# A change to a kernel

A Trainium2 kernel in raw Bass. Each change is traced through the code before it is run; then its result is given, and at the end why.

## The inputs

From the reference program:

~~~python
kernel_name = 'mk_decoder_preln_d1_seqx_r8_5bb291'
~~~

The reference program's inputs, by name, type and shape:

~~~text
x: float32 [8, 256, 128]
ctx_1024: float32 [8, 256, 128]
L0_attn_norm_w: float32 [128]
L0_attn_Wq: float32 [128, 1024]
L0_attn_Wkv: float32 [128, 2048]
L0_attn_Wout: float32 [1024, 128]
L0_attn_Wg: float32 [128, 16]
L0_ffn_Wg: float32 [128, 12]
L0_ffn_Wup: float32 [12, 128, 512]
L0_ffn_bup: float32 [12, 512]
L0_ffn_Wdown: float32 [12, 512, 128]
L0_ffn_bdown: float32 [12, 128]
~~~

## The kernel

This version passes the check below. Parts that the changes do not touch are left out, as marked.

~~~python
from contextlib import ExitStack
import numpy as np
import concourse.bass as bass
from concourse import mybir
F32 = mybir.dt.float32
BF16 = mybir.dt.bfloat16
I32 = mybir.dt.int32
ALU = mybir.AluOpType
ACT = mybir.ActivationFunctionType
AX = mybir.AxisListType
P = 128
B, S, D = 8, 256, 128
T = S // P
NT = B * T
H, DH = 16, 64
PAIRS = H // 2
VW = DH + 1
BLOCKS = 3
RH, RD = 16, 8
HALF = RH * RD * RD // 2
E, HID, TOPK = 12, 512, 3
HC = HID // P
CHUNK = 512
SCALE = DH ** -0.5
NEG = -3.0e38
FOUND = 3.0e38
LN_EPS = 1e-5
RMS_EPS = float(np.finfo(np.float32).eps)
MAGIC = float(0x5F3759DF)
MAX8 = 8
LGW = E + MAX8
def retention_tables():
    half = RD // 2
# ... lines 34 to 40 left out
    sign = np.tile([-1.0, 1.0], half)
# ... lines 42 to 47 left out
def bc(ap, dim, n):
    shape = list(ap.shape)
    return ap.unsqueeze(dim).broadcast_to(shape[:dim] + [n] + shape[dim:])
def decoder(nc, x, ctx, norm_w, wq, wkv, wout, wg, f_wg, f_wup, f_bup, f_wdown, f_bdown, tables, out):
    with ExitStack() as stack:
        def sb(name, shape, dt=F32):
            return stack.enter_context(nc.sbuf_tensor(name, shape, dt))
        def bank(name):
            return stack.enter_context(nc.psum_tensor(name, [P, 512], F32))
        def sem(name):
            return stack.enter_context(nc.semaphore(name))
# ... lines 59 to 96 left out
        pT = sb("pT", [P, 2, 2, BLOCKS * P])
# ... lines 98 to 100 left out
        oT = sb("oT", [P, PAIRS, T, P])
        x1b = sb("x1b", [P, T, D])
        x2b = sb("x2b", [P, T, D])
# ... lines 104 to 109 left out
        ctx_b = sb("ctx_b", [P, T, D])
        kq1 = sb("kq1", [P, T, D])
        kq2 = sb("kq2", [P, T, D])
        kt = sb("kt", [P, T, D])
        qt = sb("qt", [P, T, D])
        kv = sb("kv", [P, T, 2, HALF])
        prod = sb("prod", [P, HALF])
        ret = sb("ret", [P, T, D])
        lg = sb("lg", [P, T, LGW])
        top = sb("top", [P, T, MAX8])
        pick = sb("pick", [P, T, MAX8])
        rep = sb("rep", [P, T, LGW])
        hit = sb("hit", [P, T, E])
# ... lines 123 to 135 left out
        zb = bank("zb")
        tb = [bank("tb_a"), bank("tb_b")]
        ob = bank("ob")
        xb = bank("xb")
        pair_bank = [s1, [zb, ob]]
        ld_x, ld_w, ld_wo, ld_c, ld_ctx, stored = (
            sem(n) for n in ("ld_x", "ld_w", "ld_wo", "ld_c", "ld_ctx", "stored"))
        ld_e = [sem("ld_e_even"), sem("ld_e_odd")]
        consts = sem("consts")
        consts_v = sem("consts_v")
        pw_T, pw_A, aw_T, aw_A = sem("pw_T"), sem("pw_A"), sem("aw_T"), sem("aw_A")
        stat1 = sem("stat1")
        pe_S, pe_T, pe_PV, pe_OT, pe_Z, pe_XT, pe_G, pe_V, pe_OUT, pe_RET, pe_XN, pe_LG = (
            sem(n) for n in ("pe_S", "pe_T", "pe_PV", "pe_OT", "pe_Z", "pe_XT", "pe_G", "pe_V", "pe_OUT",
                             "pe_RET", "pe_XN", "pe_LG"))
        v_nm, v_PT, v_norm, v_oT, v_V, v_x1, v_xn2, v_ret, v_x2, v_xn3, v_lg, v_dl, v_cw, v_xrn, v_chain = (
            sem(n) for n in ("v_nm", "v_PT", "v_norm", "v_oT", "v_V", "v_x1", "v_xn2", "v_ret", "v_x2", "v_xn3",
                             "v_lg", "v_dl", "v_cw", "v_xrn", "v_chain"))
        a_P, a_z, a_PT, a_V, a_xT, a_ge, a_xn3T, a_el = (
            sem(n) for n in ("a_P", "a_z", "a_PT", "a_V", "a_xT", "a_ge", "a_xn3T", "a_el"))
        p_kv, p_q, p_keep, p_chain = (sem(n) for n in ("p_kv", "p_q", "p_keep", "p_chain"))
        f_bias, f_cT, f_cs, f_b, f_acc, f_up, f_gelu, f_dn, f_sum = (
            sem(n) for n in ("f_bias", "f_cT", "f_cs", "f_b", "f_acc", "f_up", "f_gelu", "f_dn", "f_sum"))
        def at(b, per, k):
            if isinstance(b, tuple):
                return b[0] * per + (b[1] * per + k)
            return b * per + k
        def wait(eng, s, value):
            if not isinstance(value, int) or value > 0:
                eng.wait_ge(s, value)
        def back(b):
            return (b[0], b[1] - 1) if isinstance(b, tuple) else b - 1
        def tile_of(b, t):
            return (b[0] * T + (b[1] * T + t)) if isinstance(b, tuple) else b * T + t
        def lagged(cur, prev, s, lag):
            b = cur if s >= lag else prev
            if b is None:
                return None
            return b, (s - lag) % PAIRS
        block = stack.enter_context(nc.Block())
        @block.sync
        def _(sp):
            sp.dma_start(x_all[:, :, :], x.rearrange("b (t p) d -> p (b t) d", p=P)).then_inc(ld_x, 16)
            sp.dma_start(wq_sb[:, :], wq).then_inc(ld_w, 16)
            sp.dma_start(wkv_sb[:, :], wkv).then_inc(ld_w, 16)
            sp.dma_start(normw_sb[:, :], norm_w.rearrange("(p a) -> p a", a=1)).then_inc(ld_c, 16)
            sp.dma_start(tab[:, :, :, :], tables).then_inc(ld_c, 16)
            sp.dma_start(wg_sb[:, :], wg).then_inc(ld_c, 16)
            sp.dma_start(ctx_b[:, :, :], ctx[0].rearrange("(t p) d -> p t d", p=P)).then_inc(ld_ctx, 16)
            sp.dma_start(wout_sb[:, :, :], wout.rearrange("(c p) d -> p c d", p=P)).then_inc(ld_wo, 16)
            sp.dma_start(fwg_sb[:, :], f_wg).then_inc(ld_wo, 16)
            sp.dma_start(bdown_sb[:, :], f_bdown).then_inc(ld_wo, 16)
            sp.dma_start(bup_rows[:, :], f_bup.rearrange("e (c p) -> (e c) p", p=P)).then_inc(ld_wo, 16)
            for e in range(2):
                sp.dma_start(wup_sb[:, e, :], f_wup[e]).then_inc(ld_e[e], 16)
                sp.dma_start(wdn_sb[:, e, :, :], f_wdown[e].rearrange("(c p) d -> p c d", p=P)).then_inc(ld_e[e], 16)
            ctx_v = ctx.rearrange("b (t p) d -> b p t d", p=P)
            with sp.Fori(0, B - 1) as i:
                sp.wait_ge(p_kv, i + 1)
                sp.dma_start(ctx_b[:, :, :], ctx_v[bass.ds(i + 1, 1)].rearrange("a p t d -> p (a t) d")).then_inc(ld_ctx, 16)
            up_v = f_wup
            dn_v = f_wdown.rearrange("e (c p) d -> e p c d", p=P)
            with sp.Fori(0, E // 2 - 1) as i:
                for e in range(2):
                    sp.wait_ge(f_dn, i * (2 * NT) + (e + 1) * NT)
                    sp.dma_start(wup_sb[:, e, :], up_v[bass.ds(i * 2 + (e + 2), 1)].rearrange("a p n -> p (a n)")).then_inc(ld_e[e], 16)
                    sp.dma_start(wdn_sb[:, e, :, :], dn_v[bass.ds(i * 2 + (e + 2), 1)].rearrange("a p c d -> p (a c) d")).then_inc(ld_e[e], 16)
            sp.wait_ge(f_sum, E * NT)
            sp.dma_start(out.rearrange("b (t p) d -> p (b t) d", p=P), x_all[:, :, :]).then_inc(stored, 16)
            sp.wait_ge(stored, 16)
        @block.gpsimd
        def _(pool):
            pool.memset(ident[:, :], 0.0).then_inc(p_chain, 1)
            pool.memset(ident16[:, :], 0.0).then_inc(p_chain, 1)
            pool.memset(mask16[:, :, :], 0.0).then_inc(p_chain, 1)
            pool.memset(tri[:, :], 1.0).then_inc(p_chain, 1)
            pool.wait_ge(p_chain, 4)
            for m in (ident, ident16):
                pool.affine_select(out=m[:, :], in_=m[:, :], compare_op=ALU.not_equal, fill=1.0, base=0,
                                   pattern=[[-1, P]], channel_multiplier=1).then_inc(consts, 1)
            pool.affine_select(out=mask16[:, :, :], in_=mask16[:, :, :], compare_op=ALU.is_ge, fill=NEG, base=0,
                               pattern=[[0, 2], [-1, P]], channel_multiplier=1).then_inc(consts, 1)
            pool.affine_select(out=tri[:, :], in_=tri[:, :], compare_op=ALU.is_ge, fill=0.0, base=0,
                               pattern=[[1, P]], channel_multiplier=-1).then_inc(consts, 1)
            pool.wait_ge(ld_c, 48)
            LINKS = 3 + 1 + 3
            BASE = 4
            def rotate(b, link0, src, dst, which):
                c, s = tab[:, 2 * which], tab[:, 2 * which + 1]
                def pairs(a):
                    return a.rearrange("p t (n two) -> p t n two", two=2)
                pool.tensor_tensor(kq1[:, :, :], src[:, :, :], c, ALU.mult).then_inc(p_chain, 1)
                for a, o in ((0, 1), (1, 0)):
                    pool.tensor_tensor(pairs(kq2[:, :, :])[:, :, :, a], pairs(src[:, :, :])[:, :, :, o],
                                       pairs(s)[:, :, :, a], ALU.mult).then_inc(p_chain, 1)
                pool.wait_ge(p_chain, at(b, LINKS, BASE + link0 + 3))
                return pool.tensor_tensor(dst[:, :, :], kq1[:, :, :], kq2[:, :, :], ALU.add)
            def outer(b):
                pool.wait_ge(ld_ctx, at(b, 16, 16))
                wait(pool, pe_RET, at(b, 4, 0))
                rotate(b, 0, ctx_b, kt, 1).then_inc(p_chain, 1)
                pool.wait_ge(p_chain, at(b, LINKS, BASE + 4))
                for t in range(T):
                    k = kt[:, t, :].rearrange("p (h d) -> p h d", h=RH)
                    v = ctx_b[:, t, :].rearrange("p (h e) -> p h e", h=RH)
                    o = kv[:, t, :, :].rearrange("p a (h d e) -> p (a h) d e", d=RD, e=RD)
                    ins = pool.tensor_tensor(o, bc(k, 3, RD), bc(v, 2, RD), ALU.mult)
                ins.then_inc(p_kv, 1)
            def queries(b):
                pool.wait_ge(v_xn2, at(b, 1, 1))
                rotate(b, 4, xn2, qt, 0).then_inc(p_q, 1)
            def keep(b):
                pool.wait_ge(v_x2, at(b, 1, 1))
                pool.tensor_copy(x_all[:, bass.ds(tile_of(b, 0), T), :], x2b[:, :, :])
                pool.wait_ge(a_xn3T, at(b, 1, 1))
                pool.tensor_copy(xn3T_all[:, bass.ds(tile_of(b, 0) * P, S)], xn3T[:, :])
                pool.wait_ge(v_cw, at(b, 1, 1))
                pool.tensor_copy(cw_all[:, bass.ds(tile_of(b, 0), T), :], cwb[:, :, :]).then_inc(p_keep, 1)
            outer(0)
            with pool.Fori(0, B - 1) as i:
                queries((i, 0))
                outer((i, 1))
                keep((i, 0))
            queries(B - 1)
            keep(B - 1)
        @block.scalar
        def _(act):
            for s in range(PAIRS):
                act.wait_ge(pw_T, s + 1)
                act.activation(wT[:, s % 2, :, :].rearrange("p a d -> p (a d)"), tb[s % 2][:, 0:2 * P], ACT.Copy).then_inc(aw_T, 1)
                act.wait_ge(pw_A, s + 1)
                for h in range(2):
                    ins = act.activation(a_sb[:, 2 * s + h, :], pair_bank[s % 2][h][:, 0:P], ACT.Copy)
                ins.then_inc(aw_A, 1)
            act.wait_ge(pw_A, PAIRS + 1)
            act.activation(bup_sb[:, :, :].rearrange("p e c -> p (e c)"), s0[:, 0:E * HC], ACT.Copy).then_inc(aw_A, 1)
            act.wait_ge(ld_c, 48)
            def xT_out(b):
                act.wait_ge(pe_XT, at(b, 1, 1))
                act.activation(xT[:, :], zb[:, 0:S], ACT.Copy, scale=normw_sb[:, 0:1]).then_inc(a_xT, 1)
            def z_out(b, s):
                act.wait_ge(pe_Z, at(b, PAIRS, s + 1))
                act.activation(z_sb[:, :, :].rearrange("p h j -> p (h j)"), zb[:, :], ACT.Copy).then_inc(a_z, 1)
            def probs(b, s):
                act.wait_ge(v_nm, at(b, PAIRS, s + 1))
                w = s % 2
                for h in range(2):
                    act.activation(p_sb[:, w, h, 0:P], s0[:, h * P:(h + 1) * P], ACT.Exp,
                                   bias=nmx[:, w, 0, h:h + 1], scale=SCALE)
                    ins = act.activation(p_sb[:, w, h, P:3 * P], s1[w][:, h * S:(h + 1) * S], ACT.Exp,
                                         bias=nmx[:, w, 1, h:h + 1], scale=SCALE)
                ins.then_inc(a_P, 1)
            def pT_out(b, s):
                act.wait_ge(pe_T, at(b, PAIRS, s + 1))
                act.activation(pT[:, s % 2, 1, :], tb[1][:, 0:BLOCKS * P], ACT.Copy).then_inc(a_PT, 1)
            def v_out(b, n, src, t, half):
                act.wait_ge(pe_V, at(b, 4, n))
                act.activation(v_sb[:, t, half * 8:half * 8 + 8, 0:DH], src[:, :].rearrange("p (h d) -> p h d", h=8), ACT.Copy).then_inc(a_V, 1)
            def step(cur, prev, nxt, s):
                if cur is not None and nxt is not None and s == PAIRS - 1:
                    xT_out(nxt)
                if (w := lagged(cur, prev, s, 1)) and (cur is not None or s < 1):
                    pT_out(*w)
                if cur is not None:
                    probs(cur, s)
                    if s + 1 < PAIRS:
                        z_out(cur, s + 1)
                    elif nxt is not None:
                        z_out(nxt, 0)
                    if s == 0:
                        act.wait_ge(pe_G, at(cur, 1, 1))
                        act.activation(gexp[:, :, :].rearrange("p t h -> p (t h)"), xb[:, 32:32 + T * H], ACT.Exp, scale=-1.0).then_inc(a_ge, 1)
                    if s == 1:
                        v_out(cur, 1, xb, 0, 0)
                        v_out(cur, 4, tb[1], 1, 0)
                if prev is not None:
                    if s == 6:
                        act.wait_ge(pe_XN, at(prev, 1, 1))
                        wait(act, p_keep, at(prev, 1, 0))
                        act.activation(xn3T[:, :], xb[:, 0:S], ACT.Copy).then_inc(a_xn3T, 1)
                    if s == 7:
                        act.wait_ge(v_dl, at(prev, 1, 1))
                        act.activation(el[:, :, :], dl[:, :, :], ACT.Exp).then_inc(a_el, 1)
            xT_out(0)
            z_out(0, 0)
# ... lines 321 to 330 left out
            with act.Fori(0, E // 2) as i:
                for e in range(2):
                    act.activation(bup_now[:, e, :], bup_sb[:, bass.ds(i * 2 + e, 1), :].rearrange("p a c -> p (a c)"), ACT.Copy).then_inc(f_bias, 1)
                    act.wait_ge(f_bias, i * 2 + (e + 1))
                    for c in range(NT * P // CHUNK):
# ... lines 336 to 341 left out
        def _(pe):
# ... lines 343 to 362 left out
            pe.transpose(s0[:, 0:E * HC], bup_rows[:, :], ident[0:E * HC, 0:E * HC]).then_inc(pw_A, 1)
            pe.wait_ge(aw_A, PAIRS + 1)
            def x_T(b):
                pe.wait_ge(v_xrn, at(b, 1, 1))
                if b != 0:
                    pe.wait_ge(a_z, at(back(b), PAIRS, PAIRS))
                    pe.wait_ge(v_oT, at(back(b), PAIRS, PAIRS - 4))
                for t in range(T):
                    ins = pe.transpose(zb[:, t * P:(t + 1) * P], xrn[:, t, :], ident[:, :])
                ins.then_inc(pe_XT, 1)
            def z_of(b, s, turned):
                wait(pe, v_oT, turned)
                if s == 0:
                    pe.wait_ge(a_xT, at(b, 1, 1))
                wait(pe, a_z, at(b, PAIRS, s))
                if s == 3:
                    pe.wait_ge(v_V, at(b, 2, 1))
                for h in range(2):
                    ins = pe.matmul(zb[:, h * S:(h + 1) * S], a_sb[:, 2 * s + h, :], xT[:, :], start=True, stop=True)
                ins.then_inc(pe_Z, 1)
            def scores(b, s):
                pe.wait_ge(a_z, at(b, PAIRS, s + 1))
                wait(pe, a_P, at(b, PAIRS, s - 1))
                w = s % 2
                zz = z_sb[:, :, :]
                s1v = s1[w][:, :].rearrange("p (h j) -> p h j", h=2)
                s0v = s0[:, 0:S].rearrange("p (h j) -> p h j", h=2)
                pe.matmul(s1v, xT[:, P:2 * P], zz, start=True, stop=False, skip_group_check=True)
                pe.matmul(s1v[:, :, P:2 * P], ident16[:, :], mask16[:, :, :], start=False, stop=True, skip_group_check=True)
                wait(pe, a_P, at(b, PAIRS, s))
                pe.matmul(s0v, xT[:, 0:P], zz[:, :, 0:P], start=True, stop=False, skip_group_check=True)
                pe.matmul(s0v, ident16[:, :], mask16[:, :, :], start=False, stop=True, skip_group_check=True).then_inc(pe_S, 1)
            def turn(b, s):
                pe.wait_ge(a_P, at(b, PAIRS, s + 1))
                wait(pe, v_PT, at(b, PAIRS, s))
                wait(pe, a_PT, at(b, PAIRS, s))
                if s == 1:
                    pe.wait_ge(v_V, at(b, 2, 2))
                    pe.wait_ge(a_V, at(b, 2, 2))
                for h in range(2):
                    for k in range(BLOCKS):
                        ins = pe.transpose(tb[h][:, k * P:(k + 1) * P], p_sb[:, s % 2, h, k * P:(k + 1) * P], ident[:, :])
                ins.then_inc(pe_T, 1)
            def weigh(b, s):
                pe.wait_ge(v_PT, at(b, PAIRS, s + 1))
                pe.wait_ge(a_PT, at(b, PAIRS, s + 1))
                wait(pe, v_norm, at(b, PAIRS, s))
                if s == 0:
                    pe.wait_ge(v_V, at(b, 2, 2))
                    pe.wait_ge(a_V, at(b, 2, 2))
                for h in range(2):
                    for qt_, blocks in ((0, (0,)), (1, (1, 2))):
                        for n, k in enumerate(blocks):
                            c = (qt_ * 2 + h) * VW
                            ins = pe.matmul(ob[:, c:c + VW], pT[:, s % 2, h, k * P:(k + 1) * P],
                                            v_sb[:, n, 2 * s + h, :], start=(n == 0), stop=(n == len(blocks) - 1))
                ins.then_inc(pe_PV, 1)
            def o_turn(b, s, z_out_of):
                pe.wait_ge(v_norm, at(b, PAIRS, s + 1))
                wait(pe, a_z, z_out_of)
                wait(pe, v_oT, at(b, PAIRS, s))
                for t in range(T):
                    ins = pe.transpose(zb[:, t * P:(t + 1) * P], o_sb[:, s % 2, t, :], ident[:, :])
                ins.then_inc(pe_OT, 1)
            def gates(b, prev):
                if prev is not None:
                    pe.wait_ge(v_nm, at(b, PAIRS, 1))
                for t in range(T):
                    ins = pe.matmul(xb[:, 32 + t * H:32 + (t + 1) * H], xT[:, t * P:(t + 1) * P], wg_sb[:, :], start=True, stop=True)
                ins.then_inc(pe_G, 1)
            def values(b, prev):
                pe.wait_ge(a_ge, at(b, 1, 1))
                plan = ((xb, 0, 0), (zb, 1, 1), (tb[0], 0, 1), (tb[1], 1, 0))
                for n, (dst, t, half) in enumerate(plan):
                    if n == 1:
                        pe.wait_ge(a_z, at(b, PAIRS, 3))
                        if prev is not None:
                            pe.wait_ge(v_oT, at(prev, PAIRS, 7))
                    if n == 2:
                        pe.wait_ge(v_PT, at(b, PAIRS, 1))
                        pe.wait_ge(a_PT, at(b, PAIRS, 1))
                    o = H * DH + half * 512
                    pe.matmul(dst[:, :], xT[:, t * P:(t + 1) * P], wkv_sb[:, o:o + 512], start=True, stop=True).then_inc(pe_V, 1)
            def project(b):
                pe.wait_ge(v_oT, at(b, PAIRS, PAIRS))
                for t in range(T):
                    for s in range(PAIRS):
                        ins = pe.matmul(xb[:, t * P:(t + 1) * P], oT[:, s, t, :], wout_sb[:, s, :], start=(s == 0), stop=(s == PAIRS - 1))
                ins.then_inc(pe_OUT, 1)
            def state(b, t, half):
                n = 2 * t + half
                if n == 0:
                    pe.wait_ge(v_x1, at(b, 1, 1))
                    pe.wait_ge(p_kv, at(b, 1, 1))
                else:
                    pe.wait_ge(v_ret, at(b, 4, n))
                if t:
                    pe.matmul(xb[:, :], ones[:, :], kv[:, 0, half, :], start=True, stop=False)
                pe.matmul(xb[:, :], tri[:, :], kv[:, t, half, :], start=(t == 0), stop=True).then_inc(pe_RET, 1)
            def ffn_in(b):
                pe.wait_ge(v_xn3, at(b, 1, 1))
                pe.wait_ge(v_ret, at(b, 4, 4))
                for t in range(T):
                    ins = pe.transpose(xb[:, t * P:(t + 1) * P], xn3[:, t, :], ident[:, :])
                ins.then_inc(pe_XN, 1)
            def logits(b):
                pe.wait_ge(a_xn3T, at(b, 1, 1))
                for t in range(T):
                    ins = pe.matmul(xb[:, t * E:(t + 1) * E], xn3T[:, t * P:(t + 1) * P], fwg_sb[:, :], start=True, stop=True)
                ins.then_inc(pe_LG, 1)
# ... lines 473 to 519 left out
            for s in range(PAIRS):
                step(None, B - 1, None, s)
            pe.wait_ge(p_keep, B)
            for n in range(NT):
                if n >= 2:
# ... lines 525 to 527 left out
                if n >= 2:
                    pe.wait_ge(f_acc, n - 1)
                pe.matmul(tb[n % 2][:, 0:P], cwT[:, n % 2, :], bdown_sb[:, :], start=True, stop=True).then_inc(f_b, 1)
            pe.wait_ge(f_acc, NT)
            nch = NT * P // CHUNK
            ups = s1 + tb
            downs = [zb, ob]
            with pe.Fori(0, E // 2) as i:
                for e in range(2):
                    pe.wait_ge(ld_e[e], i * 32 + 32)
                    for c in range(nch):
                        g = e * nch + c
                        def up(c, g):
                            for n in range(HC):
                                if isinstance(g, int):
                                    pe.wait_ge(f_gelu, i * (2 * nch * HC) + ((g - 1) * HC + n + 1)) if g > 0 else None
                                pe.matmul(ups[n][:, :], wup_sb[:, e, n * P:(n + 1) * P],
                                          xn3T_all[:, c * CHUNK:(c + 1) * CHUNK], start=True, stop=True).then_inc(f_up, 1)
# ... lines 546 to 559 left out
        def _(dve):
            dve.memset(ones[:, :], 1.0).then_inc(consts_v, 1)
            dve.memset(v_sb[:, :, :, DH:VW], 1.0).then_inc(consts_v, 1)
            dve.memset(lg[:, :, E:LGW], NEG).then_inc(consts_v, 1)
            dve.memset(pick[:, :, TOPK:MAX8], NEG).then_inc(consts_v, 1)
            def rsqrt(link, out_, val, n):
                y, a, t = nwy[:, 0:n], nwa[:, 0:n], nwt[:, 0:n]
                link(dve.tensor_single_scalar(t.bitcast(I32), val.bitcast(I32), 1, ALU.logical_shift_right))
                link(dve.tensor_scalar(y.bitcast(I32), t.bitcast(I32), -1.0, MAGIC, ALU.mult, ALU.add))
                for k in range(4):
                    link(dve.scalar_tensor_tensor(a, y, -0.5, y, ALU.mult, ALU.mult))
                    link(dve.scalar_tensor_tensor(t, a, 1.0, val, ALU.mult, ALU.mult))
                    link(dve.scalar_tensor_tensor(y if k < 3 else out_, t, 1.5, y, ALU.add, ALU.mult))
            n1 = [0]
            def link1(ins):
                n1[0] += 1
                ins.then_inc(stat1, 1)
                dve.wait_ge(stat1, n1[0])
            dve.wait_ge(ld_x, 16)
# ... lines 579 to 583 left out
            link1(ins)
            link1(dve.tensor_scalar(r_ln[:, :], mv[:, :, 1], LN_EPS, None, ALU.add))
            rsqrt(link1, r_ln[:, :], r_ln[:, :], NT)
            link1(dve.tensor_tensor(ms[:, :], r_ln[:, :], r_ln[:, :], ALU.mult))
            link1(dve.tensor_tensor(rs1[:, :], ms[:, :], mv[:, :, 1], ALU.mult))
            link1(dve.tensor_scalar(ms[:, :], rs1[:, :], RMS_EPS, None, ALU.add))
            rsqrt(link1, ms[:, :], ms[:, :], NT)
            link1(dve.tensor_tensor(rs1[:, :], ms[:, :], r_ln[:, :], ALU.mult))
            FIRST, CHAIN = 22, 71
            seen = [0]
            def chain(b):
                def link(ins, carry=False):
                    seen[0] += 1
                    ins.then_inc(v_chain, 1)
                    count = seen[0] if b == 0 else at(back(b), CHAIN, FIRST + seen[0])
                    dve.wait_ge(v_chain, count)
                    if carry:
                        dve.memset(spare[:, :], 0.0)
                return link
            def norm_in(b):
                wait(dve, pe_XT, at(b, 1, 0))
                for t in range(T):
                    n = tile_of(b, t)
                    ins = dve.tensor_scalar(xrn[:, t, :], x_all[:, bass.ds(n, 1), :].rearrange("p a d -> p (a d)"),
                                            mv[:, bass.ds(n, 1), 0], rs1[:, bass.ds(n, 1)], ALU.subtract, ALU.mult)
                ins.then_inc(v_xrn, 1)
            def maxima(b, s, link):
                dve.wait_ge(pe_S, at(b, PAIRS, s + 1))
                w = s % 2
                dve.tensor_reduce(mx[:, w, 0, :], s0[:, 0:S].rearrange("p (h j) -> p h j", h=2), AX.X, ALU.max)
                link(dve.tensor_reduce(mx[:, w, 1, :], s1[w][:, :].rearrange("p (h j) -> p h j", h=2), AX.X, ALU.max))
                dve.tensor_scalar(nmx[:, w, :, :], mx[:, w, :, :], -SCALE, None, ALU.mult).then_inc(v_nm, 1)
            def pT_out(b, s):
                dve.wait_ge(pe_T, at(b, PAIRS, s + 1))
                dve.tensor_copy(pT[:, s % 2, 0, :], tb[0][:, 0:BLOCKS * P]).then_inc(v_PT, 1)
            def normalise(b, s, link):
                if s == 0:
                    dve.wait_ge(a_ge, at(b, 1, 1))
                    link(dve.tensor_scalar(gate1[:, :, :], gexp[:, :, :], 1.0, None, ALU.add))
                    link(dve.reciprocal(gate[:, :, :], gate1[:, :, :]))
                dve.wait_ge(pe_PV, at(b, PAIRS, s + 1))
                o = ob[:, 0:4 * VW].rearrange("p (t h v) -> p t h v", t=T, h=2)
                link(dve.reciprocal(rr[:, :, :], o[:, :, :, DH]))
                link(dve.tensor_tensor(rg[:, :, :], rr[:, :, :], gate[:, :, 2 * s:2 * s + 2], ALU.mult))
                dve.tensor_tensor(o_sb[:, s % 2, :, :].rearrange("p t (h v) -> p t h v", h=2), o[:, :, :, 0:DH],
                                  bc(rg[:, :, :], 3, DH), ALU.mult).then_inc(v_norm, 1)
            def oT_out(b, s):
                dve.wait_ge(pe_OT, at(b, PAIRS, s + 1))
                dve.tensor_copy(oT[:, s, :, :].rearrange("p t i -> p (t i)"), zb[:, 0:S]).then_inc(v_oT, 1)
            def v_out(b, n, src, t, half):
                dve.wait_ge(pe_V, at(b, 4, n))
                dve.tensor_copy(v_sb[:, t, half * 8:half * 8 + 8, 0:DH], src[:, :].rearrange("p (h d) -> p h d", h=8)).then_inc(v_V, 1)
            def layernorm(link, src, dst):
                for t in range(T):
                    ins = dve.bn_stats(bst[:, t, :], src[:, t, :])
                link(ins, carry=True)
                for t in range(T):
                    ins = dve.bn_aggr(bmv[:, t, :], bst[:, t, :])
                link(ins)
                link(dve.tensor_scalar(brs[:, :], bmv[:, :, 1], LN_EPS, None, ALU.add))
                rsqrt(link, brs[:, :], brs[:, :], T)
                for t in range(T):
                    ins = dve.tensor_scalar(dst[:, t, :], src[:, t, :], bmv[:, t, 0:1], brs[:, t:t + 1], ALU.subtract, ALU.mult)
                return ins
            def first_residual(b, link):
                dve.wait_ge(pe_OUT, at(b, 1, 1))
                ins = dve.tensor_tensor(x1b[:, :, :], x_all[:, bass.ds(tile_of(b, 0), T), :],
                                        xb[:, 0:S].rearrange("p (t d) -> p t d", t=T), ALU.add)
                ins.then_inc(v_x1, 1)
                dve.wait_ge(v_x1, at(b, 1, 1))
                layernorm(link, x1b, xn2).then_inc(v_xn2, 1)
            def read_state(b, t, half, link):
                dve.wait_ge(pe_RET, at(b, 4, 2 * t + half + 1))
                if t == 0 and half == 0:
                    dve.wait_ge(p_q, at(b, 1, 1))
                q = qt[:, t, half * 64:(half + 1) * 64].rearrange("p (h d) -> p h d", h=8)
                dve.tensor_tensor(prod[:, :].rearrange("p (h e d) -> p h e d", h=8, e=RD),
                                  xb[:, :].rearrange("p (h d e) -> p h e d", h=8, d=RD),
                                  bc(q, 2, RD), ALU.mult).then_inc(v_ret, 1)
                dve.wait_ge(v_ret, at(b, 4, 2 * t + half + 1))
                link(dve.tensor_reduce(ret[:, t, half * 64:(half + 1) * 64], prod[:, :].rearrange("p (n d) -> p n d", d=RD), AX.X, ALU.add))
            def second_residual(b, link):
                wait(dve, p_keep, at(b, 1, 0))
                dve.tensor_tensor(x2b[:, :, :], x1b[:, :, :], ret[:, :, :], ALU.add).then_inc(v_x2, 1)
                dve.wait_ge(v_x2, at(b, 1, 1))
                layernorm(link, x2b, xn3).then_inc(v_xn3, 1)
            def route_a(b, link):
                dve.wait_ge(pe_LG, at(b, 1, 1))
                dve.tensor_copy(lg[:, :, 0:E], xb[:, 0:T * E].rearrange("p (t e) -> p t e", t=T)).then_inc(v_lg, 1)
                dve.wait_ge(consts_v, 4)
                dve.wait_ge(v_lg, at(b, 1, 1))
                for t in range(T):
                    ins = dve.max(top[:, t, :], lg[:, t, :])
                link(ins)
                dve.tensor_tensor(dl[:, :, :], lg[:, :, 0:E], bc(top[:, :, 0], 2, E), ALU.subtract).then_inc(v_dl, 1)
                link(dve.tensor_copy(pick[:, :, 0:TOPK], top[:, :, 0:TOPK]), carry=True)
                for t in range(T):
                    ins = dve.match_replace(rep[:, t, :], pick[:, t, :], lg[:, t, :], FOUND)
                link(ins)
                link(dve.tensor_single_scalar(hit[:, :, :], rep[:, :, 0:E], FOUND, ALU.is_equal))
            def route_b(b, link):
                dve.wait_ge(a_el, at(b, 1, 1))
                wait(dve, p_keep, at(b, 1, 0))
                link(dve.tensor_tensor(hit[:, :, :], hit[:, :, :], el[:, :, :], ALU.mult))
                link(dve.tensor_reduce(es[:, :], hit[:, :, :], AX.X, ALU.add))
                link(dve.reciprocal(er[:, :], es[:, :]))
                dve.tensor_tensor(cwb[:, :, :], hit[:, :, :], bc(er[:, :], 2, E), ALU.mult).then_inc(v_cw, 1)
            def step(cur, prev, s):
                link = chain(cur if cur is not None else prev + 1)
                if cur is not None:
                    maxima(cur, s, link)
                if prev is not None and s == 7:
                    route_a(prev, link)
                if (w := lagged(cur, prev, s, 1)) and (cur is not None or s < 1):
                    pT_out(*w)
                if (w := lagged(cur, prev, s, 2)) and (cur is not None or s < 2):
                    normalise(*w, link)
                if (w := lagged(cur, prev, s, 3)) and (cur is not None or s < 3):
                    oT_out(*w)
                if cur is not None and s == 1:
                    v_out(cur, 2, zb, 1, 1)
                    v_out(cur, 3, tb[0], 0, 1)
                if prev is not None:
                    if s == 3:
                        first_residual(prev, link)
                    if s in (4, 5):
                        read_state(prev, s - 4, 0, link)
                        read_state(prev, s - 4, 1, link)
                    if s == 5:
                        second_residual(prev, link)
                    if s == 7:
                        route_b(prev, link)
            def batch(cur, prev, nxt):
                seen[0] = 0
                for s in range(PAIRS):
                    step(cur, prev, s)
                    if s == 6 and nxt is not None:
                        norm_in(nxt)
                assert cur is None or seen[0] == (FIRST if prev is None else CHAIN), seen
            norm_in(0)
            batch(0, None, 1)
# ... lines 725 to 727 left out
            batch(None, B - 1, None)
            dve.wait_ge(p_keep, B)
            for n in range(NT):
                dve.wait_ge(f_cT, n + 1)
# ... lines 732 to 734 left out
                dve.wait_ge(f_b, n + 1)
                dve.tensor_tensor(x_all[:, n, :], x_all[:, n, :], tb[n % 2][:, 0:P], ALU.add).then_inc(f_acc, 1)
            dve.wait_ge(f_acc, NT)
            with dve.Fori(0, E // 2) as i:
                for e in range(2):
                    for c in range(NT * P // CHUNK):
                        g = e * 4 + c
                        for t in range(CHUNK // P):
# ... lines 743 to 748 left out
                            dve.scalar_tensor_tensor(x_all[:, n, :], (zb, ob)[c % 2][:, t * P:(t + 1) * P],
                                                     cw_all[:, n, bass.ds(i * 2 + e, 1)], x_all[:, n, :],
                                                     ALU.mult, ALU.add).then_inc(f_sum, 1)
                dve.wait_ge(f_sum, i * (2 * NT) + 2 * NT)
_INS = ['x', 'ctx_1024', 'L0_attn_norm_w', 'L0_attn_Wq', 'L0_attn_Wkv', 'L0_attn_Wout', 'L0_attn_Wg', 'L0_ffn_Wg',
        'L0_ffn_Wup', 'L0_ffn_bup', 'L0_ffn_Wdown', 'L0_ffn_bdown']
def kernel(**inputs):
# ... lines 756 to 762 left out
    for name, a in arrays.items():
        args.append(nc.dram_tensor(name, a.shape, mybir.dt.from_np(a.dtype), kind="ExternalInput").ap())
    args.append(nc.dram_tensor("out_0", (B, S, D), F32, kind="ExternalOutput").ap())
# ... lines 766 to 769 left out
~~~

## The check

Each version is built for the chip and then run in the instruction-level simulator with its race detector on. The run must end, and the outputs must be finite and agree with the reference within bounds. A version can fail by a data race, a semaphore race, a deadlock, NaN or inf, wrong values, a read of memory that it has not written, or a refusal by the build. The simulator fills memory that was never written with NaN and refuses most reads of bytes that still belong to an earlier tile.

## Change 1, to the kernel above

~~~diff
--- before.py
+++ after.py
@@ -113,6 +113,8 @@
         kt = sb("kt", [P, T, D])
         qt = sb("qt", [P, T, D])
         kv = sb("kv", [P, T, 2, HALF])
+        sum4 = sb("sum4", [P, HALF // RD, 4])
+        sum2 = sb("sum2", [P, HALF // RD, 2])
         prod = sb("prod", [P, HALF])
         ret = sb("ret", [P, T, D])
         lg = sb("lg", [P, T, LGW])
@@ -148,12 +150,13 @@
         pe_S, pe_T, pe_PV, pe_OT, pe_Z, pe_XT, pe_G, pe_V, pe_OUT, pe_RET, pe_XN, pe_LG = (
             sem(n) for n in ("pe_S", "pe_T", "pe_PV", "pe_OT", "pe_Z", "pe_XT", "pe_G", "pe_V", "pe_OUT",
                              "pe_RET", "pe_XN", "pe_LG"))
-        v_nm, v_PT, v_norm, v_oT, v_V, v_x1, v_xn2, v_ret, v_x2, v_xn3, v_lg, v_dl, v_cw, v_xrn, v_chain = (
-            sem(n) for n in ("v_nm", "v_PT", "v_norm", "v_oT", "v_V", "v_x1", "v_xn2", "v_ret", "v_x2", "v_xn3",
+        v_nm, v_norm, v_V, v_x1, v_xn2, v_ret, v_xn3, v_lg, v_dl, v_cw, v_xrn, v_chain = (
+            sem(n) for n in ("v_nm", "v_norm", "v_V", "v_x1", "v_xn2", "v_ret", "v_xn3",
                              "v_lg", "v_dl", "v_cw", "v_xrn", "v_chain"))
-        a_P, a_z, a_PT, a_V, a_xT, a_ge, a_xn3T, a_el = (
-            sem(n) for n in ("a_P", "a_z", "a_PT", "a_V", "a_xT", "a_ge", "a_xn3T", "a_el"))
-        p_kv, p_q, p_keep, p_chain = (sem(n) for n in ("p_kv", "p_q", "p_keep", "p_chain"))
+        a_P, a_z, a_PT, a_oT, a_V, a_xT, a_ge, a_xn3T, a_el = (
+            sem(n) for n in ("a_P", "a_z", "a_PT", "a_oT", "a_V", "a_xT", "a_ge", "a_xn3T", "a_el"))
+        p_kv, p_q, p_sum, p_ret, p_x2, p_keep, p_chain = (
+            sem(n) for n in ("p_kv", "p_q", "p_sum", "p_ret", "p_x2", "p_keep", "p_chain"))
         f_bias, f_cT, f_cs, f_b, f_acc, f_up, f_gelu, f_dn, f_sum = (
             sem(n) for n in ("f_bias", "f_cT", "f_cs", "f_b", "f_acc", "f_up", "f_gelu", "f_dn", "f_sum"))
         def at(b, per, k):
@@ -241,11 +244,25 @@
                     o = kv[:, t, :, :].rearrange("p a (h d e) -> p (a h) d e", d=RD, e=RD)
                     ins = pool.tensor_tensor(o, bc(k, 3, RD), bc(v, 2, RD), ALU.mult)
                 ins.then_inc(p_kv, 1)
+            def retained(b):
+                for t in range(T):
+                    for half in range(2):
+                        pool.wait_ge(v_ret, at(b, 4, 2 * t + half + 1))
+                        n = 2 * (2 * t + half)
+                        q4, q2 = sum4[:, :, :], sum2[:, :, :]
+                        pr = prod[:, :].rearrange("p (n d) -> p n d", d=RD)
+                        pool.tensor_tensor(q4, pr[:, :, 0:4], pr[:, :, 4:8], ALU.add).then_inc(p_sum, 1)
+                        pool.wait_ge(p_sum, at(b, 8, n + 1))
+                        pool.tensor_tensor(q2, q4[:, :, 0:2], q4[:, :, 2:4], ALU.add).then_inc(p_sum, 1)
+                        pool.wait_ge(p_sum, at(b, 8, n + 2))
+                        pool.tensor_tensor(ret[:, t, half * 64:(half + 1) * 64], q2[:, :, 0], q2[:, :, 1], ALU.add).then_inc(p_ret, 1)
+                pool.wait_ge(p_ret, at(b, 4, 4))
+                pool.tensor_tensor(x2b[:, :, :], x1b[:, :, :], ret[:, :, :], ALU.add).then_inc(p_x2, 1)
             def queries(b):
                 pool.wait_ge(v_xn2, at(b, 1, 1))
                 rotate(b, 4, xn2, qt, 0).then_inc(p_q, 1)
             def keep(b):
-                pool.wait_ge(v_x2, at(b, 1, 1))
+                pool.wait_ge(p_x2, at(b, 1, 1))
                 pool.tensor_copy(x_all[:, bass.ds(tile_of(b, 0), T), :], x2b[:, :, :])
                 pool.wait_ge(a_xn3T, at(b, 1, 1))
                 pool.tensor_copy(xn3T_all[:, bass.ds(tile_of(b, 0) * P, S)], xn3T[:, :])
@@ -254,9 +271,11 @@
             outer(0)
             with pool.Fori(0, B - 1) as i:
                 queries((i, 0))
+                retained((i, 0))
                 outer((i, 1))
                 keep((i, 0))
             queries(B - 1)
+            retained(B - 1)
             keep(B - 1)
         @block.scalar
         def _(act):
@@ -287,7 +306,12 @@
                 ins.then_inc(a_P, 1)
             def pT_out(b, s):
                 act.wait_ge(pe_T, at(b, PAIRS, s + 1))
-                act.activation(pT[:, s % 2, 1, :], tb[1][:, 0:BLOCKS * P], ACT.Copy).then_inc(a_PT, 1)
+                for h in range(2):
+                    ins = act.activation(pT[:, s % 2, h, :], tb[h][:, 0:BLOCKS * P], ACT.Copy)
+                ins.then_inc(a_PT, 1)
+            def oT_out(b, s):
+                act.wait_ge(pe_OT, at(b, PAIRS, s + 1))
+                act.activation(oT[:, s, :, :].rearrange("p t i -> p (t i)"), zb[:, 0:S], ACT.Copy).then_inc(a_oT, 1)
             def v_out(b, n, src, t, half):
                 act.wait_ge(pe_V, at(b, 4, n))
                 act.activation(v_sb[:, t, half * 8:half * 8 + 8, 0:DH], src[:, :].rearrange("p (h d) -> p h d", h=8), ACT.Copy).then_inc(a_V, 1)
@@ -297,11 +321,14 @@
                 if (w := lagged(cur, prev, s, 1)) and (cur is not None or s < 1):
                     pT_out(*w)
                 if cur is not None:
-                    probs(cur, s)
                     if s + 1 < PAIRS:
                         z_out(cur, s + 1)
                     elif nxt is not None:
                         z_out(nxt, 0)
+                    probs(cur, s)
+                if (w := lagged(cur, prev, s, 3)) and (cur is not None or s < 3):
+                    oT_out(*w)
+                if cur is not None:
                     if s == 0:
                         act.wait_ge(pe_G, at(cur, 1, 1))
                         act.activation(gexp[:, :, :].rearrange("p t h -> p (t h)"), xb[:, 32:32 + T * H], ACT.Exp, scale=-1.0).then_inc(a_ge, 1)
@@ -366,12 +393,12 @@
                 pe.wait_ge(v_xrn, at(b, 1, 1))
                 if b != 0:
                     pe.wait_ge(a_z, at(back(b), PAIRS, PAIRS))
-                    pe.wait_ge(v_oT, at(back(b), PAIRS, PAIRS - 4))
+                    pe.wait_ge(a_oT, at(back(b), PAIRS, PAIRS - 4))
                 for t in range(T):
                     ins = pe.transpose(zb[:, t * P:(t + 1) * P], xrn[:, t, :], ident[:, :])
                 ins.then_inc(pe_XT, 1)
             def z_of(b, s, turned):
-                wait(pe, v_oT, turned)
+                wait(pe, a_oT, turned)
                 if s == 0:
                     pe.wait_ge(a_xT, at(b, 1, 1))
                 wait(pe, a_z, at(b, PAIRS, s))
@@ -394,7 +421,6 @@
                 pe.matmul(s0v, ident16[:, :], mask16[:, :, :], start=False, stop=True, skip_group_check=True).then_inc(pe_S, 1)
             def turn(b, s):
                 pe.wait_ge(a_P, at(b, PAIRS, s + 1))
-                wait(pe, v_PT, at(b, PAIRS, s))
                 wait(pe, a_PT, at(b, PAIRS, s))
                 if s == 1:
                     pe.wait_ge(v_V, at(b, 2, 2))
@@ -404,7 +430,6 @@
                         ins = pe.transpose(tb[h][:, k * P:(k + 1) * P], p_sb[:, s % 2, h, k * P:(k + 1) * P], ident[:, :])
                 ins.then_inc(pe_T, 1)
             def weigh(b, s):
-                pe.wait_ge(v_PT, at(b, PAIRS, s + 1))
                 pe.wait_ge(a_PT, at(b, PAIRS, s + 1))
                 wait(pe, v_norm, at(b, PAIRS, s))
                 if s == 0:
@@ -420,7 +445,7 @@
             def o_turn(b, s, z_out_of):
                 pe.wait_ge(v_norm, at(b, PAIRS, s + 1))
                 wait(pe, a_z, z_out_of)
-                wait(pe, v_oT, at(b, PAIRS, s))
+                wait(pe, a_oT, at(b, PAIRS, s))
                 for t in range(T):
                     ins = pe.transpose(zb[:, t * P:(t + 1) * P], o_sb[:, s % 2, t, :], ident[:, :])
                 ins.then_inc(pe_OT, 1)
@@ -437,14 +462,13 @@
                     if n == 1:
                         pe.wait_ge(a_z, at(b, PAIRS, 3))
                         if prev is not None:
-                            pe.wait_ge(v_oT, at(prev, PAIRS, 7))
+                            pe.wait_ge(a_oT, at(prev, PAIRS, 7))
                     if n == 2:
-                        pe.wait_ge(v_PT, at(b, PAIRS, 1))
                         pe.wait_ge(a_PT, at(b, PAIRS, 1))
                     o = H * DH + half * 512
                     pe.matmul(dst[:, :], xT[:, t * P:(t + 1) * P], wkv_sb[:, o:o + 512], start=True, stop=True).then_inc(pe_V, 1)
             def project(b):
-                pe.wait_ge(v_oT, at(b, PAIRS, PAIRS))
+                pe.wait_ge(a_oT, at(b, PAIRS, PAIRS))
                 for t in range(T):
                     for s in range(PAIRS):
                         ins = pe.matmul(xb[:, t * P:(t + 1) * P], oT[:, s, t, :], wout_sb[:, s, :], start=(s == 0), stop=(s == PAIRS - 1))
@@ -566,10 +590,10 @@
                 y, a, t = nwy[:, 0:n], nwa[:, 0:n], nwt[:, 0:n]
                 link(dve.tensor_single_scalar(t.bitcast(I32), val.bitcast(I32), 1, ALU.logical_shift_right))
                 link(dve.tensor_scalar(y.bitcast(I32), t.bitcast(I32), -1.0, MAGIC, ALU.mult, ALU.add))
-                for k in range(4):
+                for k in range(3):
                     link(dve.scalar_tensor_tensor(a, y, -0.5, y, ALU.mult, ALU.mult))
                     link(dve.scalar_tensor_tensor(t, a, 1.0, val, ALU.mult, ALU.mult))
-                    link(dve.scalar_tensor_tensor(y if k < 3 else out_, t, 1.5, y, ALU.add, ALU.mult))
+                    link(dve.scalar_tensor_tensor(y if k < 2 else out_, t, 1.5, y, ALU.add, ALU.mult))
             n1 = [0]
             def link1(ins):
                 n1[0] += 1
@@ -589,7 +613,7 @@
             link1(dve.tensor_scalar(ms[:, :], rs1[:, :], RMS_EPS, None, ALU.add))
             rsqrt(link1, ms[:, :], ms[:, :], NT)
             link1(dve.tensor_tensor(rs1[:, :], ms[:, :], r_ln[:, :], ALU.mult))
-            FIRST, CHAIN = 22, 71
+            FIRST, CHAIN = 22, 61
             seen = [0]
             def chain(b):
                 def link(ins, carry=False):
@@ -613,9 +637,6 @@
                 dve.tensor_reduce(mx[:, w, 0, :], s0[:, 0:S].rearrange("p (h j) -> p h j", h=2), AX.X, ALU.max)
                 link(dve.tensor_reduce(mx[:, w, 1, :], s1[w][:, :].rearrange("p (h j) -> p h j", h=2), AX.X, ALU.max))
                 dve.tensor_scalar(nmx[:, w, :, :], mx[:, w, :, :], -SCALE, None, ALU.mult).then_inc(v_nm, 1)
-            def pT_out(b, s):
-                dve.wait_ge(pe_T, at(b, PAIRS, s + 1))
-                dve.tensor_copy(pT[:, s % 2, 0, :], tb[0][:, 0:BLOCKS * P]).then_inc(v_PT, 1)
             def normalise(b, s, link):
                 if s == 0:
                     dve.wait_ge(a_ge, at(b, 1, 1))
@@ -627,9 +648,6 @@
                 link(dve.tensor_tensor(rg[:, :, :], rr[:, :, :], gate[:, :, 2 * s:2 * s + 2], ALU.mult))
                 dve.tensor_tensor(o_sb[:, s % 2, :, :].rearrange("p t (h v) -> p t h v", h=2), o[:, :, :, 0:DH],
                                   bc(rg[:, :, :], 3, DH), ALU.mult).then_inc(v_norm, 1)
-            def oT_out(b, s):
-                dve.wait_ge(pe_OT, at(b, PAIRS, s + 1))
-                dve.tensor_copy(oT[:, s, :, :].rearrange("p t i -> p (t i)"), zb[:, 0:S]).then_inc(v_oT, 1)
             def v_out(b, n, src, t, half):
                 dve.wait_ge(pe_V, at(b, 4, n))
                 dve.tensor_copy(v_sb[:, t, half * 8:half * 8 + 8, 0:DH], src[:, :].rearrange("p (h d) -> p h d", h=8)).then_inc(v_V, 1)
@@ -652,20 +670,19 @@
                 ins.then_inc(v_x1, 1)
                 dve.wait_ge(v_x1, at(b, 1, 1))
                 layernorm(link, x1b, xn2).then_inc(v_xn2, 1)
-            def read_state(b, t, half, link):
-                dve.wait_ge(pe_RET, at(b, 4, 2 * t + half + 1))
-                if t == 0 and half == 0:
+            def read_state(b, t, half):
+                n = 2 * t + half
+                dve.wait_ge(pe_RET, at(b, 4, n + 1))
+                if n == 0:
                     dve.wait_ge(p_q, at(b, 1, 1))
+                else:
+                    dve.wait_ge(p_ret, at(b, 4, n))
                 q = qt[:, t, half * 64:(half + 1) * 64].rearrange("p (h d) -> p h d", h=8)
                 dve.tensor_tensor(prod[:, :].rearrange("p (h e d) -> p h e d", h=8, e=RD),
                                   xb[:, :].rearrange("p (h d e) -> p h e d", h=8, d=RD),
                                   bc(q, 2, RD), ALU.mult).then_inc(v_ret, 1)
-                dve.wait_ge(v_ret, at(b, 4, 2 * t + half + 1))
-                link(dve.tensor_reduce(ret[:, t, half * 64:(half + 1) * 64], prod[:, :].rearrange("p (n d) -> p n d", d=RD), AX.X, ALU.add))
-            def second_residual(b, link):
-                wait(dve, p_keep, at(b, 1, 0))
-                dve.tensor_tensor(x2b[:, :, :], x1b[:, :, :], ret[:, :, :], ALU.add).then_inc(v_x2, 1)
-                dve.wait_ge(v_x2, at(b, 1, 1))
+            def third_layernorm(b, link):
+                dve.wait_ge(p_x2, at(b, 1, 1))
                 layernorm(link, x2b, xn3).then_inc(v_xn3, 1)
             def route_a(b, link):
                 dve.wait_ge(pe_LG, at(b, 1, 1))
@@ -694,12 +711,10 @@
                     maxima(cur, s, link)
                 if prev is not None and s == 7:
                     route_a(prev, link)
-                if (w := lagged(cur, prev, s, 1)) and (cur is not None or s < 1):
-                    pT_out(*w)
+                if prev is not None and s in (4, 5):
+                    read_state(prev, s - 4, 0)
                 if (w := lagged(cur, prev, s, 2)) and (cur is not None or s < 2):
                     normalise(*w, link)
-                if (w := lagged(cur, prev, s, 3)) and (cur is not None or s < 3):
-                    oT_out(*w)
                 if cur is not None and s == 1:
                     v_out(cur, 2, zb, 1, 1)
                     v_out(cur, 3, tb[0], 0, 1)
@@ -707,10 +722,9 @@
                     if s == 3:
                         first_residual(prev, link)
                     if s in (4, 5):
-                        read_state(prev, s - 4, 0, link)
-                        read_state(prev, s - 4, 1, link)
+                        read_state(prev, s - 4, 1)
                     if s == 5:
-                        second_residual(prev, link)
+                        third_layernorm(prev, link)
                     if s == 7:
                         route_b(prev, link)
             def batch(cur, prev, nxt):
~~~

### Trace

**1. Hunks, in order.**
- New `sum4` [P,64,4] and `sum2` [P,64,2], 1024 + 512 bytes per partition.
- Semaphores `v_PT`, `v_oT`, `v_x2` go; `a_oT`, `p_sum`, `p_ret`, `p_x2` come.
- Pool: new `retained` (prod to sum4, sum2, ret, x2b); `keep` waits `p_x2`; `retained` sits between `queries` and `outer`.
- ACT: `pT_out` copies both `tb` banks; new `oT_out` reads `zb`; `z_out` moves ahead of `probs`.
- PE: `v_oT` waits become `a_oT`; `v_PT` waits go.
- DVE: `rsqrt` has 3 rounds; CHAIN is 61; `pT_out`, `oT_out`, the reduce and the residual go; the first `read_state` of steps 4 and 5 precedes `normalise`.

**2. Chain count.** `rsqrt` now makes 2 + 9 = 11 links, so `layernorm` makes 14. A steady batch has 8 for maxima, 8·2 + 2 = 18 for normalise, 28 for two layernorms, 4 in `route_a` and 3 in `route_b`: 61. The first batch has 8 + 6·2 + 2 = 22. The assert holds, and `at(back(b), 61, 22 + seen)` starts at 22 for b=1, 83 for b=2 and 449 for the last drain.

**3. Accuracy.** Does a third round suffice? A start error near 3.4e-2 goes to about 1.8e-3, 5e-6, then below fp32 rounding. The last round writes `out_` through `k < 2`, and every step is linked. Values hold.

**4. Pool reduction.** `prod` is (h e) by d: 64 groups of 8. The chain adds 4+4, 2+2, 1+1, giving 64 values for each `ret` slice, the same index as the old reduce. All operands are in SBUF, as GpSimd requires. `p_sum` targets use n = 0, 2, 4, 6, so the waits are 1..8 in batch 0 and 9..16 in batch 1. Each increment is followed by a wait before the next.

**5. Could DVE overwrite `prod` early?** For n=1..3 DVE waits `p_ret` at n, and `p_ret` follows the `p_sum` waits that prove `prod` was read. For n=0 it waits `p_q` of the batch, which Pool issues after the previous `retained` and its `p_ret` 4. `sum2` is rewritten only after the next `v_ret`, itself behind `p_ret`. Across batches `pool.wait_ge(p_ret, at(b, 4, 4))` serves.

**6. `ret`, `x1b`, `x2b`.** `x1b` is written before `v_x1`, which precedes `v_xn2`, which `queries` awaits. DVE's next `x1b` write comes after its own `p_x2` wait. DVE's reads of `x2b` finish before `v_xn3`; PE and ACT carry that to `a_xn3T`, awaited in `keep`. The removed `p_keep` wait guarded the `keep` copy of `x2b`; now both copy and rewrite are on Pool. Each core handles its own partitions in order, and the waits on later `p_sum` and `p_ret` increments lie between them. Closed.

**7. PT on ACT alone.** `tb[0]` and `tb[1]` are both read before the single `a_PT`, whose increment is on the second copy of ACT's FIFO. `turn` and `weigh` wait `a_PT`. `values` n=2 waits `a_PT` 1 before writing `tb[0]`; DVE's read of it ends at `v_V` 2, which `turn` s=1 awaits. The `pT` slot reuse still rests on `pe_T`, after the earlier `weigh`, since the Trainium skill's TensorE page states that matmuls complete in program order.

**8. `oT_out` behind `z_out` on ACT: a cycle?** Step s runs pT(s-1), z(s+1), probs(s), oT(s-3). If PE turned o before `z_of` in a step, `z_of` would need an oT that ACT has queued behind that z. PE's `step` is left out, but helpers hint at the order. `z_of` s=3 waits `v_V` 1 for `zb` after `values`, and `o_turn` has no such wait, so `z_of` likely leads in step 2. `x_T` wants oT count 4 at step 7, items 0..3, all issued by ACT by the end of step 6. `values` n=1 wants `a_z` 3 and oT 7 of the previous batch; ACT issues both in step 1 before its `v_out`. The printed counts form no cycle.

**9. `z_sb` overwrite.** Formerly `probs(s)` forced ACT to see `pe_S` before `z_out(s+1)` rewrote `z_sb`. Does anything do so now? `z_out(s+1)` waits `pe_Z`, incremented by `z_of(s+1)`. If `scores(s)` precedes `z_of(s+1)` on PE, in-order completion covers the read. The call order is unprinted. At step 7 the passing ACT runs `xT_out(nxt)` first, and `scores(7)` reads `xT`, so there `scores` must precede `x_T` and therefore `z_of(nxt, 0)`. The same order in other steps is likely but not proved.

**10. DVE's earlier `read_state`.** At step 4 it needs `pe_RET` 1 and `p_q`. PE's `state` needs `v_x1` from DVE step 3. If step 4's `weigh(2)` and `o_turn(1)` come first, both need only `v_norm` 2, from step 3. `maxima(4)` already released `probs(4)`. Step 5 repeats this one item higher: `weigh(3)` needs `v_norm` 3 from step 4. `state` n waits `v_ret` n, so `xb` stays protected. Pool has no wait on `v_norm` itself. No cycle with `state` in the matching step.

**11. Remaining ACT order.** In step 6 `oT_out(3)` precedes the `xn3T` copy. This would block only if PE ran `logits` before `o_turn(3)` in that step; DVE uses logits at step 7. The unprinted order decides, and nothing printed shows such a cycle. In the drain, `lagged(None, B-1, s, 3)` with s < 3 gives items 5, 6, 7, so `a_oT` reaches 64 and `project` proceeds. `oT` item 0 is rewritten after `pe_OT`, the same PE ordering that the old DVE copy used.

**12. Weighing.** Counts, values, new buffers and cross-engine guards close. The riskiest access is ACT's earlier write of `z_sb`, closed by `act.wait_ge(pe_Z, at(b, PAIRS, s + 1))` provided `scores` leads on PE, as step 7 indicates. The forecast is a pass, with a race on `z_sb` or a stall from unprinted order as the residual risk.

Verdict before the run: it passes the check (chance of passing: 83 in 100).

### Result

The version passed the check.

## Why change 1 passed

A near version failed with a data race:

~~~text
RaceCondition: Single-core race (core 0)
READ(x2b) without proper synchronization with prior op WRITE(x2b) which is Pool instruction #218, but this READ is only synchronized with Pool instructions through #217.
Prior Instruction I-288 :  PL TensorTensor wait:S[p_ret]>=32 out=[dt.float32@x2b_set:[[256, 128], [1, 256]]] in=[dt.float32@x1b_set:[[256, 128], [1, 256]], dt.float32@ret_set:[[256, 128], [1, 256]]] op=AluOpType.add  update:S[p_x2]++1
Current Instruction I-289 :  PL TensorCopy out=[dt.float32@x_all_set+1792:[[2048, 128], [1, 256]]] in=[dt.float32@x2b_set:[[256, 128], [1, 256]]] 
~~~

From that version to this one:

~~~diff
--- before.py
+++ after.py
@@ -263,4 +263,5 @@
                 rotate(b, 4, xn2, qt, 0).then_inc(p_q, 1)
             def keep(b):
+                pool.wait_ge(p_x2, at(b, 1, 1))
                 pool.tensor_copy(x_all[:, bass.ds(tile_of(b, 0), T), :], x2b[:, :, :])
                 pool.wait_ge(a_xn3T, at(b, 1, 1))
~~~

The easiest place to break was Pool's own pair on `x2b`. `retained` ends with `pool.tensor_tensor(x2b[:, :, :], x1b[:, :, :], ret[:, :, :], ALU.add).then_inc(p_x2, 1)`, and after the loop `keep(B - 1)` follows it at once, its first copy reading `x2b`. The line that holds is `pool.wait_ge(p_x2, at(b, 1, 1))` in `keep`.

The near version lacks exactly that line. Its message names the pair: I-288 writes `x2b` after `p_ret>=32`, and I-289 copies it to `x_all_set+1792`. With b = 7, 7·4 + 4 = 32 and 7·2·128 = 1792, so this is the last batch. The wait on `p_ret` covers Pool only through #217; the write is #218.

Inside the loop `outer((i, 1))` stands between the two, and its `p_chain` waits need later Pool instructions, which likely explains why the last batch is named. The rule: a Pool read needs a wait covering the earlier Pool write, or an explicit drain between the two; queue order is not enough. Before the change DVE wrote `x2b`, and `keep` waited on `v_x2`.

Both operands have the same start partition and extent. The GPSIMD page warns of a different core's writes, so harm on a chip without the wait is not run and open.

The trace in hindsight. Step 1 noted that `keep` waits `p_x2`, but no later step tested the write of `x2b` against that copy. Step 6 took that copy only against the next rewrite, and step 12 named `z_sb` as the riskiest access. The pass was reached without closing the risk that the near run exposes.

The counts stand: 61, 22, 83, 449 and 64. Steps 8 to 11, and the `pT` reuse in step 7, rested on PE's call order, which is left out. The pass settles for the simulator the open doubts over `z_sb` in step 9 and a stall in step 11; on a chip neither is run.

To carry over. When a producer moves onto the Pool queue that also holds its consumer, check that a wait on the producer's own increment, or on that of a later Pool compute instruction, or an explicit drain, stands before the read, and check the code after the loop separately, where instructions that separated the pair may be missing.
